# A change to a kernel

A Trainium2 kernel in raw Bass. Each change is traced through the code before it is run; then its result is given, and at the end why.

## The inputs

From the reference program:

~~~python
kernel_name = 'mk_dlrm_tower_d1_rec_r8_8ceab6'
~~~

The reference program's inputs, by name, type and shape:

~~~text
dense_ctx: float32 [512, 16]
ids: int32 [512, 27]
tbl_0: float32 [1250, 128]
tbl_1: float32 [1250, 128]
tbl_2: float32 [1000, 128]
tbl_3: float32 [1000, 128]
tbl_4: float32 [125000, 128]
tbl_5: float32 [12500, 128]
tbl_6: float32 [1000, 128]
tbl_7: float32 [1000, 128]
tbl_8: float32 [1250, 128]
tbl_9: float32 [12500, 128]
tbl_10: float32 [1000, 128]
tbl_11: float32 [1000, 128]
tbl_12: float32 [12500, 128]
tbl_13: float32 [1250, 128]
tbl_14: float32 [12500, 128]
tbl_15: float32 [1000, 128]
tbl_16: float32 [12500, 128]
tbl_17: float32 [12500, 128]
tbl_18: float32 [1000, 128]
tbl_19: float32 [1250, 128]
tbl_20: float32 [1250, 128]
tbl_21: float32 [1000, 128]
tbl_22: float32 [12500, 128]
tbl_23: float32 [1250, 128]
tbl_24: float32 [12500, 128]
tbl_25: float32 [1000, 128]
tbl_26: float32 [1250, 128]
W_top1: float32 [367, 512]
b_top1: float32 [512]
W_top2: float32 [512, 256]
b_top2: float32 [256]
W_top3: float32 [256, 1]
~~~

## The kernel

This version passes the check below.

~~~python
import numpy as np
TABLE_ROWS = [1250, 1250, 1000, 1000, 125000, 12500, 1000, 1000, 1250, 12500, 1000, 1000, 12500, 1250,
              12500, 1000, 12500, 12500, 1000, 1250, 1250, 1000, 12500, 1250, 12500, 1000, 1250]
FEATURES = len(TABLE_ROWS)
BATCH, EMBED, DENSE, HID1, HID2 = 512, 128, 16, 512, 256
PICKED_ROWS = 1000
PICKED = [f for f, rows in enumerate(TABLE_ROWS) if rows == PICKED_ROWS][:7]
FETCHED = [f for f in range(FEATURES) if f not in PICKED]
SLOTS = FETCHED + PICKED
PICKS = len(PICKED)
QUAD = 32
GROUP = 32
GROUPS = BATCH // GROUP
PER_FETCH = 128 // GROUP
FETCHES = len(FETCHED) // PER_FETCH
TILE = 128
TILES = BATCH // TILE
GROUPS_PER_TILE = TILE // GROUP
SET = 4
SETS = GROUP // SET
STEPS = 7
PICK_K = 125
PICK_CHUNKS = PICKED_ROWS // PICK_K
CHUNKS1, CHUNKS2 = HID1 // 128, HID2 // 128
RAW_RING = 6
TABLE_RING = 3
def plan():
    order = []
    for n in range(PICKS):
        order.append(("pick", n))
        if n >= 1:
            order.append(("turn", n - 1))
    turned = PICKS - 1
    after = []
    for g in range(GROUPS):
        while turned < GROUPS and turned <= g + max(1, 6 - g // 2):
            order.append(("turn", turned))
            turned += 1
        order.append(("dots", g))
        if after:
            order.append(after.pop(0))
        if g % GROUPS_PER_TILE == GROUPS_PER_TILE - 1:
            t = g // GROUPS_PER_TILE
            after += [("layer1", t), ("layer2", t), ("layer3", t)]
    return order + after
def build(nc, table, fetch_ids, fetch_base, pick_ids, pick_tables, pick_rows, dense, w1, b1, w2, b2, w3, y):
    import concourse.bass as bass
    from concourse import mybir
    from contextlib import ExitStack
    F32, F32R, I32 = mybir.dt.float32, mybir.dt.float32r, mybir.dt.int32
    ALU, ACT = mybir.AluOpType, mybir.ActivationFunctionType
    ctx = ExitStack()
    with ctx:
        def sb(name, shape, dt=F32):
            return ctx.enter_context(nc.sbuf_tensor(name, shape, dt))
        def pb(name, shape):
            return ctx.enter_context(nc.psum_tensor(name, shape, F32))
        def sem(name):
            return ctx.enter_context(nc.semaphore(name))
        ids_sb = sb("ids_sb", [128, GROUPS * FETCHES], I32)
        base_sb = sb("base_sb", [128, GROUPS * FETCHES], I32)
        rows_sb = sb("rows_sb", [128, GROUPS * FETCHES], I32)
        raw = sb("raw", [128, RAW_RING, FETCHES, EMBED])
        pick_ids_sb = sb("pick_ids_sb", [128, PICKS, BATCH], I32)
        pick_rows_sb = sb("pick_rows_sb", [128, PICK_CHUNKS])
        tab = sb("tab", [128, TABLE_RING, PICK_CHUNKS * EMBED])
        tab_hi = sb("tab_hi", [128, TABLE_RING, PICK_CHUNKS * EMBED], F32R)
        tab_lo = sb("tab_lo", [128, TABLE_RING, PICK_CHUNKS * EMBED], F32R)
        onehot = sb("onehot", [128, PICK_CHUNKS, BATCH], F32R)
        emb = sb("emb", [128, BATCH, QUAD])
        dots = sb("dots", [128, STEPS, BATCH])
        w1_sb = sb("w1_sb", [128, STEPS, HID1])
        w2_sb = sb("w2_sb", [128, CHUNKS1, HID2])
        w3_sb = sb("w3_sb", [128, CHUNKS2])
        b1_sb = sb("b1_sb", [128, CHUNKS1])
        b2_sb = sb("b2_sb", [128, CHUNKS2])
        ident = sb("ident", [128, 128])
        h1 = sb("h1", [128, CHUNKS1, TILE])
        h2 = sb("h2", [128, CHUNKS2, TILE])
        y_sb = sb("y_sb", [1, BATCH])
        turn_ps = pb("turn_ps", [128, 2, 512])
        dots_ps = pb("dots_ps", [128, 4, 512])
        acc_ps = pb("acc_ps", [128, 2, 512])
        ids_in = sem("ids_in")
        rows_ready = sem("rows_ready")
        ident_ready = sem("ident_ready")
        raw_in = [sem(f"raw_in{r}") for r in range(RAW_RING)]
        pick_rows_in = sem("pick_rows_in")
        pick_ids_in = [sem(f"pick_ids_in{n}") for n in range(PICKS)]
        tab_in = [sem(f"tab_in{r}") for r in range(TABLE_RING)]
        hi_ready = sem("hi_ready")
        lo_ready = sem("lo_ready")
        onehot_ready = sem("onehot_ready")
        onehot_used = sem("onehot_used")
        pick_out = sem("pick_out")
        turned_a = sem("turned_a")
        turned_b = sem("turned_b")
        turn_out_a = sem("turn_out_a")
        turn_out_b = sem("turn_out_b")
        pad_zero = sem("pad_zero")
        dense_zero = sem("dense_zero")
        dense_in = sem("dense_in")
        w1_in = sem("w1_in")
        w23_in = sem("w23_in")
        dotted = sem("dotted")
        dots_out_act = sem("dots_out_act")
        dots_out_dve = sem("dots_out_dve")
        layer1_a = sem("layer1_a")
        layer1_b = sem("layer1_b")
        h1_a = sem("h1_a")
        h1_b = sem("h1_b")
        layer2_done = sem("layer2_done")
        h2_ready = sem("h2_ready")
        layer3_done = sem("layer3_done")
        y_ready = sem("y_ready")
        y_written = sem("y_written")
        FIRST_FETCHES = 3
        order = plan()
        COLS = SET * FEATURES
        def turn_out(engine_copy, g, bank):
            a, b = (0, FIRST_FETCHES) if bank == 0 else (FIRST_FETCHES, FETCHES)
            src = turn_ps[:, bank, 0:(b - a) * 128].rearrange("p (f s) -> p f s", s=GROUP)
            dst = emb[:, g * GROUP:(g + 1) * GROUP, PER_FETCH * a:PER_FETCH * b].rearrange("p s f -> p f s")
            return engine_copy(dst, src)
        def dots_out(engine_copy, g, s):
            half = 2 * (g % 2)
            for c in range(4):
                n = STEPS if c < 3 else FEATURES - 3 * STEPS
                src = dots_ps[QUAD * s:QUAD * (s + 1), half:half + 2, 0:4 * COLS].rearrange(
                    "p b (q x) -> p b q x", q=4)[:, :, :, FEATURES * s + STEPS * c:FEATURES * s + STEPS * c + n]
                dst = dots[QUAD * c:QUAD * (c + 1), 0:n, g * GROUP:(g + 1) * GROUP].rearrange(
                    "p t (b q s) -> p b q t s", b=2, q=4)[:, :, :, :, s]
                last = engine_copy(dst, src)
            return last
        block = ctx.enter_context(nc.Block())
        @block.sync
        def _(sp):
            sp.dma_start(ids_sb[:, :], fetch_ids).then_inc(ids_in, 16)
            sp.dma_start(base_sb[:, :], fetch_base).then_inc(ids_in, 16)
            sp.dma_start(pick_rows_sb[:, :], pick_rows).then_inc(pick_rows_in, 16)
            for n in range(PICKS):
                sp.dma_start(pick_ids_sb[:, n, :], pick_ids[n:n + 1, :].broadcast_to([128, BATCH])).then_inc(pick_ids_in[n], 16)
                if n >= TABLE_RING:
                    sp.wait_ge(lo_ready, n - TABLE_RING + 1)
                    sp.wait_ge(hi_ready, n - TABLE_RING + 1)
                rows = pick_tables[n].rearrange("(p c) d -> p (c d)", c=PICK_CHUNKS)
                sp.dma_start(tab[0:120, n % TABLE_RING, :], rows[0:120, :]).then_inc(tab_in[n % TABLE_RING], 16)
                sp.dma_start(tab[120:PICK_K, n % TABLE_RING, :], rows[120:PICK_K, :]).then_inc(tab_in[n % TABLE_RING], 16)
                if n == 2:
                    sp.dma_start(w1_sb[:, :, :], w1).then_inc(w1_in, 16)
            sp.dma_start(w2_sb[:, :, :], w2.rearrange("(c p) n -> p c n", p=128)).then_inc(w23_in, 16)
            sp.dma_start(w3_sb[:, :], w3).then_inc(w23_in, 16)
            sp.dma_start(b1_sb[:, :], b1).then_inc(w23_in, 16)
            sp.dma_start(b2_sb[:, :], b2).then_inc(w23_in, 16)
            sp.wait_ge(dense_zero, 1)
            sp.dma_start(dots[3 * QUAD:3 * QUAD + DENSE, STEPS - 1, :], dense).then_inc(dense_in, 16)
            sp.wait_ge(y_ready, TILES)
            sp.dma_start(y, y_sb[:, :]).then_inc(y_written, 16)
            sp.wait_ge(y_written, 16)
        @block.gpsimd
        def _(pool):
            nc.gpsimd.memset(ident[:, :], 0.0).then_inc(ident_ready, 1)
            pool.wait_ge(ident_ready, 1)
            nc.gpsimd.affine_select(out=ident[:, :], in_=ident[:, :], compare_op=ALU.not_equal, fill=1.0, base=0,
                                    pattern=[[-1, 128]], channel_multiplier=1).then_inc(ident_ready, 1)
            nc.gpsimd.memset(emb[:, :, FEATURES:QUAD], 0.0).then_inc(pad_zero, 1)
            pool.wait_ge(rows_ready, 1)
            for g in range(GROUPS):
                if g >= RAW_RING:
                    pool.wait_ge(turned_b, g - RAW_RING + 1)
                for k in range(FETCHES):
                    at = g * FETCHES + k
                    pool.indirect_dma_start(raw[:, g % RAW_RING, k, :], None, table,
                                            bass.IndirectOffsetOnAxis(rows_sb[:, at:at + 1], 0)).then_inc(
                                                raw_in[g % RAW_RING], 16)
        @block.vector
        def _(dve):
            dve.wait_ge(ids_in, 32)
            nc.vector.tensor_tensor(rows_sb[:, :], ids_sb[:, :], base_sb[:, :], ALU.add).then_inc(rows_ready, 1)
            nc.vector.memset(dots[3 * QUAD:4 * QUAD, STEPS - 1, :], 0.0).then_inc(dense_zero, 1)
            dve.wait_ge(pick_rows_in, 16)
            for kind, n in order:
                if kind == "pick":
                    dve.wait_ge(pick_ids_in[n], 16)
                    for c in range(PICK_CHUNKS):
                        if n >= 1:
                            dve.wait_ge(onehot_used, (n - 1) * PICK_CHUNKS + c + 1)
                        nc.vector.tensor_scalar(onehot[0:PICK_K, c, :], pick_ids_sb[0:PICK_K, n, :],
                                                pick_rows_sb[0:PICK_K, c:c + 1], None, ALU.is_equal).then_inc(onehot_ready, 1)
                        if c == 0:
                            dve.wait_ge(hi_ready, n + 1)
                            dve.wait_ge(tab_in[n % TABLE_RING], 32 * (n // TABLE_RING + 1))
                            if n >= TABLE_RING:
                                dve.wait_ge(onehot_used, PICK_CHUNKS * (n - TABLE_RING + 1))
                            nc.vector.tensor_tensor(tab_lo[0:PICK_K, n % TABLE_RING, :], tab[0:PICK_K, n % TABLE_RING, :],
                                                    tab_hi[0:PICK_K, n % TABLE_RING, :].bitcast(F32), ALU.subtract).then_inc(lo_ready, 1)
                elif kind == "dots":
                    dve.wait_ge(dotted, n + 1)
                    dots_out(nc.vector.tensor_copy, n, 2)
                    dots_out(nc.vector.tensor_copy, n, 3).then_inc(dots_out_dve, 1)
                elif kind == "layer1":
                    if n == 0:
                        dve.wait_ge(w23_in, 64)
                    if n >= 1:
                        dve.wait_ge(layer2_done, n)
                    dve.wait_ge(layer1_b, n + 1)
                    for m in (2, 3):
                        last = nc.vector.tensor_scalar(h1[:, m, :], acc_ps[:, 1, 128 * (m - 2):128 * (m - 1)],
                                                       b1_sb[:, m:m + 1], 0.0, ALU.add, ALU.max)
                    last.then_inc(h1_b, 1)
        @block.scalar
        def _(act):
            def high_half(n):
                act.wait_ge(tab_in[n % TABLE_RING], 32 * (n // TABLE_RING + 1))
                if n >= TABLE_RING:
                    act.wait_ge(onehot_used, PICK_CHUNKS * (n - TABLE_RING + 1))
                nc.scalar.copy(tab_hi[0:PICK_K, n % TABLE_RING, :], tab[0:PICK_K, n % TABLE_RING, :]).then_inc(hi_ready, 1)
            for kind, n in order:
                if kind == "pick":
                    if n == 0:
                        high_half(0)
                    if n + 1 < PICKS:
                        high_half(n + 1)
                    if n >= 1:
                        act.wait_ge(onehot_used, PICK_CHUNKS * n)
                        nc.scalar.copy(emb[:, :, len(FETCHED) + n - 1], acc_ps[:, (n - 1) % 2, :]).then_inc(pick_out, 1)
                elif kind == "turn":
                    act.wait_ge(turned_a, n + 1)
                    turn_out(nc.scalar.copy, n, 0).then_inc(turn_out_a, 1)
                    act.wait_ge(turned_b, n + 1)
                    turn_out(nc.scalar.copy, n, 1).then_inc(turn_out_b, 1)
                    if n == PICKS - 2:
                        act.wait_ge(onehot_used, PICK_CHUNKS * PICKS)
                        nc.scalar.copy(emb[:, :, FEATURES - 1], acc_ps[:, (PICKS - 1) % 2, :]).then_inc(pick_out, 1)
                elif kind == "dots":
                    act.wait_ge(dotted, n + 1)
                    dots_out(nc.scalar.copy, n, 0)
                    dots_out(nc.scalar.copy, n, 1).then_inc(dots_out_act, 1)
                elif kind == "layer1":
                    if n == 0:
                        act.wait_ge(w23_in, 64)
                    if n >= 1:
                        act.wait_ge(layer2_done, n)
                    act.wait_ge(layer1_a, n + 1)
                    for m in (0, 1):
                        last = nc.scalar.activation(h1[:, m, :], acc_ps[:, 0, 128 * m:128 * (m + 1)], ACT.Relu,
                                                    bias=b1_sb[:, m:m + 1])
                    last.then_inc(h1_a, 1)
                elif kind == "layer2":
                    if n >= 1:
                        act.wait_ge(layer3_done, n)
                    act.wait_ge(layer2_done, n + 1)
                    for m in range(CHUNKS2):
                        last = nc.scalar.activation(h2[:, m, :], acc_ps[:, 0, 128 * m:128 * (m + 1)], ACT.Relu,
                                                    bias=b2_sb[:, m:m + 1])
                    last.then_inc(h2_ready, 1)
                else:
                    act.wait_ge(layer3_done, n + 1)
                    nc.scalar.copy(y_sb[:, n * TILE:(n + 1) * TILE], acc_ps[0:1, 1, 0:TILE]).then_inc(y_ready, 1)
        @block.tensor
        def _(pe):
            for kind, n in order:
                if kind == "pick":
                    pe.wait_ge(hi_ready, n + 1)
                    pe.wait_ge(lo_ready, n + 1)
                    if n >= 2:
                        pe.wait_ge(pick_out, n - 1)
                    for c in range(PICK_CHUNKS):
                        pe.wait_ge(onehot_ready, n * PICK_CHUNKS + c + 1)
                        nc.tensor.matmul(acc_ps[:, n % 2, :], tab_hi[0:PICK_K, n % TABLE_RING, EMBED * c:EMBED * (c + 1)],
                                         onehot[0:PICK_K, c, :], start=c == 0, stop=False)
                        last = nc.tensor.matmul(acc_ps[:, n % 2, :], tab_lo[0:PICK_K, n % TABLE_RING, EMBED * c:EMBED * (c + 1)],
                                                onehot[0:PICK_K, c, :], start=False, stop=c == PICK_CHUNKS - 1)
                        last.then_inc(onehot_used, 1)
                elif kind == "turn":
                    if n == 0:
                        pe.wait_ge(ident_ready, 2)
                    pe.wait_ge(raw_in[n % RAW_RING], 16 * FETCHES * (n // RAW_RING + 1))
                    if n >= 1:
                        pe.wait_ge(turn_out_a, n)
                    for k in range(FETCHES):
                        if k == FIRST_FETCHES and n >= 1:
                            pe.wait_ge(turn_out_b, n)
                        bank, at = (0, k) if k < FIRST_FETCHES else (1, k - FIRST_FETCHES)
                        last = nc.tensor.transpose(turn_ps[:, bank, 128 * at:128 * (at + 1)], raw[:, n % RAW_RING, k, :], ident[:, :])
                        if k == FIRST_FETCHES - 1:
                            last.then_inc(turned_a, 1)
                    last.then_inc(turned_b, 1)
                elif kind == "dots":
                    if n == 0:
                        pe.wait_ge(pad_zero, 1)
                        pe.wait_ge(pick_out, PICKS)
                    pe.wait_ge(turn_out_a, n + 1)
                    pe.wait_ge(turn_out_b, n + 1)
                    if n >= 2:
                        pe.wait_ge(dots_out_act, n - 1)
                        pe.wait_ge(dots_out_dve, n - 1)
                    for q in range(SETS):
                        at = n * GROUP + SET * q
                        bank = 2 * (n % 2) + q // 4
                        last = nc.tensor.matmul(dots_ps[:, bank, COLS * (q % 4):COLS * (q % 4 + 1)],
                                                emb[:, at:at + SET, :].rearrange("p s f -> p (s f)"),
                                                emb[:, at:at + SET, 0:FEATURES], start=True, stop=True)
                    last.then_inc(dotted, 1)
                elif kind == "layer1":
                    done = GROUPS_PER_TILE * (n + 1)
                    pe.wait_ge(dots_out_act, done)
                    pe.wait_ge(dots_out_dve, done)
                    if n == 0:
                        pe.wait_ge(w1_in, 16)
                        pe.wait_ge(dense_in, 16)
                    if n >= 1:
                        pe.wait_ge(h2_ready, n)
                        pe.wait_ge(y_ready, n)
                    for m in range(CHUNKS1):
                        for t in range(STEPS):
                            last = nc.tensor.matmul(acc_ps[:, m // 2, 128 * (m % 2):128 * (m % 2 + 1)],
                                                    w1_sb[:, t, 128 * m:128 * (m + 1)], dots[:, t, n * TILE:(n + 1) * TILE],
                                                    start=t == 0, stop=t == STEPS - 1)
                        if m == 1:
                            last.then_inc(layer1_a, 1)
                    last.then_inc(layer1_b, 1)
                elif kind == "layer2":
                    pe.wait_ge(h1_a, n + 1)
                    pe.wait_ge(h1_b, n + 1)
                    if n == 0:
                        pe.wait_ge(w23_in, 64)
                    for m in range(CHUNKS2):
                        for k in range(CHUNKS1):
                            last = nc.tensor.matmul(acc_ps[:, 0, 128 * m:128 * (m + 1)], w2_sb[:, k, 128 * m:128 * (m + 1)],
                                                    h1[:, k, :], start=k == 0, stop=k == CHUNKS1 - 1)
                    last.then_inc(layer2_done, 1)
                else:
                    pe.wait_ge(h2_ready, n + 1)
                    for k in range(CHUNKS2):
                        last = nc.tensor.matmul(acc_ps[0:1, 1, 0:TILE], w3_sb[:, k:k + 1], h2[:, k, :],
                                                start=k == 0, stop=k == CHUNKS2 - 1)
                    last.then_inc(layer3_done, 1)
def kernel(**inputs):
    import concourse.bacc as bacc
    from concourse import mybir
    from concourse.bass_utils import run_bass_kernel_spmd
    tables = [np.ascontiguousarray(inputs[f"tbl_{f}"]) for f in range(FEATURES)]
    ids = np.ascontiguousarray(inputs["ids"])
    fetch_ids = ids[:, FETCHED].reshape(GROUPS, GROUP, FETCHES, PER_FETCH).transpose(3, 1, 0, 2).reshape(128, -1)
    starts = np.concatenate([[0], np.cumsum([TABLE_ROWS[f] for f in FETCHED])[:-1]]).astype(np.int32)
    base = np.broadcast_to(starts.reshape(1, 1, FETCHES, PER_FETCH), (GROUPS, GROUP, FETCHES, PER_FETCH))
    pick_rows = np.arange(PICK_K * PICK_CHUNKS, dtype=np.float32).reshape(PICK_K, PICK_CHUNKS)
    pick_rows = np.concatenate([pick_rows, np.zeros((128 - PICK_K, PICK_CHUNKS), np.float32)])
    W1 = np.ascontiguousarray(inputs["W_top1"])
    w1 = np.zeros((4, QUAD, STEPS, HID1), W1.dtype)
    for j in range(1, FEATURES):
        for i in range(j):
            lo, hi = sorted((SLOTS[i], SLOTS[j]))
            w1[j // STEPS, i, j % STEPS] = W1[hi * (hi - 1) // 2 + lo]
    w1[3, 0:DENSE, STEPS - 1] = W1[FEATURES * (FEATURES - 1) // 2:]
    arrays = {
        "table": np.concatenate([tables[f] for f in FETCHED]),
        "fetch_ids": fetch_ids,
        "fetch_base": base.transpose(3, 1, 0, 2).reshape(128, -1),
        "pick_ids": ids[:, PICKED].T,
        **{f"pick_table{n}": tables[f] for n, f in enumerate(PICKED)},
        "pick_rows": pick_rows,
        "dense": inputs["dense_ctx"].T,
        "w1": w1.reshape(128, STEPS, HID1),
        "b1": inputs["b_top1"].reshape(CHUNKS1, 128).T,
        "w2": inputs["W_top2"],
        "b2": inputs["b_top2"].reshape(CHUNKS2, 128).T,
        "w3": inputs["W_top3"].reshape(CHUNKS2, 128).T,
    }
    arrays = {k: np.ascontiguousarray(a) for k, a in arrays.items()}
    nc = bacc.Bacc("TRN2", target_bir_lowering=False, num_devices=1)
    ap = {k: nc.dram_tensor(f"in_{k}", a.shape, mybir.dt.from_np(a.dtype), kind="ExternalInput").ap() for k, a in arrays.items()}
    y = nc.dram_tensor("out_y", (1, BATCH), mybir.dt.float32, kind="ExternalOutput").ap()
    build(nc, ap["table"], ap["fetch_ids"], ap["fetch_base"], ap["pick_ids"], [ap[f"pick_table{n}"] for n in range(PICKS)],
          ap["pick_rows"], ap["dense"], ap["w1"], ap["b1"], ap["w2"], ap["b2"], ap["w3"], y)
    r = run_bass_kernel_spmd(nc, [{f"in_{k}": a for k, a in arrays.items()}], core_ids=[0])
    return r.results[0]["out_y"].reshape(BATCH, 1)
~~~

## The check

Each version is built for the chip and then run in the instruction-level simulator with its race detector on. The run must end, and the outputs must be finite and agree with the reference within bounds. A version can fail by a data race, a semaphore race, a deadlock, NaN or inf, wrong values, a read of memory that it has not written, or a refusal by the build. The simulator fills memory that was never written with NaN and refuses most reads of bytes that still belong to an earlier tile.

## Change 1, to the kernel above

~~~diff
--- before.py
+++ after.py
@@ -18,7 +18,14 @@
 GROUPS_PER_TILE = TILE // GROUP
 SET = 4
 SETS = GROUP // SET
-STEPS = 7
+BLOCK = 9
+BLOCKS = FEATURES // BLOCK
+PLACES = 2 * BLOCK - 1
+QUAD_PLACES = [(0, 5), (5, 8), (8, 13), (13, PLACES)]
+STEPS = max(b - a for a, b in QUAD_PLACES)
+DENSE_QUAD, DENSE_STEP = 3, STEPS - 1
+WARM_UPS = 16
+TURNED_BEFORE = [5, 5, 6, 6, 8, 9, 9, 9, 11, 12, 12, 13, 15, 15, 15, 15]
 PICK_K = 125
 PICK_CHUNKS = PICKED_ROWS // PICK_K
 CHUNKS1, CHUNKS2 = HID1 // 128, HID2 // 128
@@ -33,7 +40,7 @@
     turned = PICKS - 1
     after = []
     for g in range(GROUPS):
-        while turned < GROUPS and turned <= g + max(1, 6 - g // 2):
+        while turned <= TURNED_BEFORE[g]:
             order.append(("turn", turned))
             turned += 1
         order.append(("dots", g))
@@ -43,7 +50,7 @@
             t = g // GROUPS_PER_TILE
             after += [("layer1", t), ("layer2", t), ("layer3", t)]
     return order + after
-def build(nc, table, fetch_ids, fetch_base, pick_ids, pick_tables, pick_rows, dense, w1, b1, w2, b2, w3, y):
+def build(nc, table, fetch_ids, pick_ids, pick_tables, pick_rows, dense, w1, b1, w2, b2, w3, y):
     import concourse.bass as bass
     from concourse import mybir
     from contextlib import ExitStack
@@ -57,8 +64,7 @@
             return ctx.enter_context(nc.psum_tensor(name, shape, F32))
         def sem(name):
             return ctx.enter_context(nc.semaphore(name))
-        ids_sb = sb("ids_sb", [128, GROUPS * FETCHES], I32)
-        base_sb = sb("base_sb", [128, GROUPS * FETCHES], I32)
+        ids_sb = sb("ids_sb", [128, 2, GROUPS * FETCHES], I32)
         rows_sb = sb("rows_sb", [128, GROUPS * FETCHES], I32)
         raw = sb("raw", [128, RAW_RING, FETCHES, EMBED])
         pick_ids_sb = sb("pick_ids_sb", [128, PICKS, BATCH], I32)
@@ -124,28 +130,31 @@
             return engine_copy(dst, src)
         def dots_out(engine_copy, g, s):
             half = 2 * (g % 2)
-            for c in range(4):
-                n = STEPS if c < 3 else FEATURES - 3 * STEPS
-                src = dots_ps[QUAD * s:QUAD * (s + 1), half:half + 2, 0:4 * COLS].rearrange(
-                    "p b (q x) -> p b q x", q=4)[:, :, :, FEATURES * s + STEPS * c:FEATURES * s + STEPS * c + n]
-                dst = dots[QUAD * c:QUAD * (c + 1), 0:n, g * GROUP:(g + 1) * GROUP].rearrange(
-                    "p t (b q s) -> p b q t s", b=2, q=4)[:, :, :, :, s]
-                last = engine_copy(dst, src)
+            for block in reversed(range(BLOCKS)):
+                rows = QUAD if block == BLOCKS - 1 else BLOCK * (block + 1)
+                for c, (k0, k1) in enumerate(QUAD_PLACES):
+                    j = FEATURES * s + (BLOCK * block + 1 + k0) % FEATURES
+                    src = dots_ps[QUAD * s:QUAD * s + rows, half:half + 2, 0:4 * COLS].rearrange(
+                        "p b (q x) -> p b q x", q=4)[:, :, :, j:j + k1 - k0]
+                    dst = dots[QUAD * c:QUAD * c + rows, 0:k1 - k0, g * GROUP:(g + 1) * GROUP].rearrange(
+                        "p t (b q s) -> p b q t s", b=2, q=4)[:, :, :, :, s]
+                    last = engine_copy(dst, src)
             return last
+        def load_table(queue, n):
+            rows = pick_tables[n].rearrange("(p c) d -> p (c d)", c=PICK_CHUNKS)
+            queue.dma_start(tab[0:120, n % TABLE_RING, :], rows[0:120, :]).then_inc(tab_in[n % TABLE_RING], 16)
+            queue.dma_start(tab[120:PICK_K, n % TABLE_RING, :], rows[120:PICK_K, :]).then_inc(tab_in[n % TABLE_RING], 16)
         block = ctx.enter_context(nc.Block())
         @block.sync
         def _(sp):
-            sp.dma_start(ids_sb[:, :], fetch_ids).then_inc(ids_in, 16)
-            sp.dma_start(base_sb[:, :], fetch_base).then_inc(ids_in, 16)
+            sp.dma_start(ids_sb[:, :, :], fetch_ids.rearrange("i p n -> p i n")).then_inc(ids_in, 16)
             sp.dma_start(pick_rows_sb[:, :], pick_rows).then_inc(pick_rows_in, 16)
             for n in range(PICKS):
                 sp.dma_start(pick_ids_sb[:, n, :], pick_ids[n:n + 1, :].broadcast_to([128, BATCH])).then_inc(pick_ids_in[n], 16)
                 if n >= TABLE_RING:
                     sp.wait_ge(lo_ready, n - TABLE_RING + 1)
                     sp.wait_ge(hi_ready, n - TABLE_RING + 1)
-                rows = pick_tables[n].rearrange("(p c) d -> p (c d)", c=PICK_CHUNKS)
-                sp.dma_start(tab[0:120, n % TABLE_RING, :], rows[0:120, :]).then_inc(tab_in[n % TABLE_RING], 16)
-                sp.dma_start(tab[120:PICK_K, n % TABLE_RING, :], rows[120:PICK_K, :]).then_inc(tab_in[n % TABLE_RING], 16)
+                    load_table(sp, n)
                 if n == 2:
                     sp.dma_start(w1_sb[:, :, :], w1).then_inc(w1_in, 16)
             sp.dma_start(w2_sb[:, :, :], w2.rearrange("(c p) n -> p c n", p=128)).then_inc(w23_in, 16)
@@ -153,7 +162,7 @@
             sp.dma_start(b1_sb[:, :], b1).then_inc(w23_in, 16)
             sp.dma_start(b2_sb[:, :], b2).then_inc(w23_in, 16)
             sp.wait_ge(dense_zero, 1)
-            sp.dma_start(dots[3 * QUAD:3 * QUAD + DENSE, STEPS - 1, :], dense).then_inc(dense_in, 16)
+            sp.dma_start(dots[DENSE_QUAD * QUAD:DENSE_QUAD * QUAD + DENSE, DENSE_STEP, :], dense).then_inc(dense_in, 16)
             sp.wait_ge(y_ready, TILES)
             sp.dma_start(y, y_sb[:, :]).then_inc(y_written, 16)
             sp.wait_ge(y_written, 16)
@@ -163,7 +172,6 @@
             pool.wait_ge(ident_ready, 1)
             nc.gpsimd.affine_select(out=ident[:, :], in_=ident[:, :], compare_op=ALU.not_equal, fill=1.0, base=0,
                                     pattern=[[-1, 128]], channel_multiplier=1).then_inc(ident_ready, 1)
-            nc.gpsimd.memset(emb[:, :, FEATURES:QUAD], 0.0).then_inc(pad_zero, 1)
             pool.wait_ge(rows_ready, 1)
             for g in range(GROUPS):
                 if g >= RAW_RING:
@@ -175,9 +183,9 @@
                                                 raw_in[g % RAW_RING], 16)
         @block.vector
         def _(dve):
-            dve.wait_ge(ids_in, 32)
-            nc.vector.tensor_tensor(rows_sb[:, :], ids_sb[:, :], base_sb[:, :], ALU.add).then_inc(rows_ready, 1)
-            nc.vector.memset(dots[3 * QUAD:4 * QUAD, STEPS - 1, :], 0.0).then_inc(dense_zero, 1)
+            nc.vector.memset(emb[:, :, FEATURES:QUAD], 0.0).then_inc(pad_zero, 1)
+            dve.wait_ge(ids_in, 16)
+            nc.vector.tensor_tensor(rows_sb[:, :], ids_sb[:, 0, :], ids_sb[:, 1, :], ALU.add).then_inc(rows_ready, 1)
             dve.wait_ge(pick_rows_in, 16)
             for kind, n in order:
                 if kind == "pick":
@@ -187,13 +195,18 @@
                             dve.wait_ge(onehot_used, (n - 1) * PICK_CHUNKS + c + 1)
                         nc.vector.tensor_scalar(onehot[0:PICK_K, c, :], pick_ids_sb[0:PICK_K, n, :],
                                                 pick_rows_sb[0:PICK_K, c:c + 1], None, ALU.is_equal).then_inc(onehot_ready, 1)
-                        if c == 0:
+                        if c == (PICK_CHUNKS - 1 if n == 0 else 0):
                             dve.wait_ge(hi_ready, n + 1)
                             dve.wait_ge(tab_in[n % TABLE_RING], 32 * (n // TABLE_RING + 1))
                             if n >= TABLE_RING:
                                 dve.wait_ge(onehot_used, PICK_CHUNKS * (n - TABLE_RING + 1))
                             nc.vector.tensor_tensor(tab_lo[0:PICK_K, n % TABLE_RING, :], tab[0:PICK_K, n % TABLE_RING, :],
                                                     tab_hi[0:PICK_K, n % TABLE_RING, :].bitcast(F32), ALU.subtract).then_inc(lo_ready, 1)
+                    if n == 0:
+                        for c, (k0, k1) in enumerate(QUAD_PLACES):
+                            if k1 - k0 < STEPS:
+                                last = nc.vector.memset(dots[QUAD * c:QUAD * (c + 1), k1 - k0:STEPS, :], 0.0)
+                        last.then_inc(dense_zero, 1)
                 elif kind == "dots":
                     dve.wait_ge(dotted, n + 1)
                     dots_out(nc.vector.tensor_copy, n, 2)
@@ -210,6 +223,8 @@
                     last.then_inc(h1_b, 1)
         @block.scalar
         def _(act):
+            for n in range(TABLE_RING):
+                load_table(act, n)
             def high_half(n):
                 act.wait_ge(tab_in[n % TABLE_RING], 32 * (n // TABLE_RING + 1))
                 if n >= TABLE_RING:
@@ -259,22 +274,31 @@
                     nc.scalar.copy(y_sb[:, n * TILE:(n + 1) * TILE], acc_ps[0:1, 1, 0:TILE]).then_inc(y_ready, 1)
         @block.tensor
         def _(pe):
+            pe.wait_ge(ident_ready, 2)
+            for _ in range(WARM_UPS):
+                nc.tensor.matmul(turn_ps[:, 1, 0:128], ident[:, :], ident[:, :], start=True, stop=True)
             for kind, n in order:
                 if kind == "pick":
                     pe.wait_ge(hi_ready, n + 1)
-                    pe.wait_ge(lo_ready, n + 1)
+                    if n >= 1:
+                        pe.wait_ge(lo_ready, n + 1)
                     if n >= 2:
                         pe.wait_ge(pick_out, n - 1)
-                    for c in range(PICK_CHUNKS):
-                        pe.wait_ge(onehot_ready, n * PICK_CHUNKS + c + 1)
-                        nc.tensor.matmul(acc_ps[:, n % 2, :], tab_hi[0:PICK_K, n % TABLE_RING, EMBED * c:EMBED * (c + 1)],
-                                         onehot[0:PICK_K, c, :], start=c == 0, stop=False)
-                        last = nc.tensor.matmul(acc_ps[:, n % 2, :], tab_lo[0:PICK_K, n % TABLE_RING, EMBED * c:EMBED * (c + 1)],
-                                                onehot[0:PICK_K, c, :], start=False, stop=c == PICK_CHUNKS - 1)
-                        last.then_inc(onehot_used, 1)
+                    passes = [[(tab_hi, c)] for c in range(PICK_CHUNKS)] + [[(tab_lo, c)] for c in range(PICK_CHUNKS)]
+                    if n >= 1:
+                        passes = [[(tab_hi, c), (tab_lo, c)] for c in range(PICK_CHUNKS)]
+                    for products in passes:
+                        for part, c in products:
+                            if part is tab_hi:
+                                pe.wait_ge(onehot_ready, n * PICK_CHUNKS + c + 1)
+                            elif n == 0 and c == 0:
+                                pe.wait_ge(lo_ready, 1)
+                            last = nc.tensor.matmul(acc_ps[:, n % 2, :], part[0:PICK_K, n % TABLE_RING, EMBED * c:EMBED * (c + 1)],
+                                                    onehot[0:PICK_K, c, :], start=part is tab_hi and c == 0,
+                                                    stop=part is tab_lo and c == PICK_CHUNKS - 1)
+                        if part is tab_lo:
+                            last.then_inc(onehot_used, 1)
                 elif kind == "turn":
-                    if n == 0:
-                        pe.wait_ge(ident_ready, 2)
                     pe.wait_ge(raw_in[n % RAW_RING], 16 * FETCHES * (n // RAW_RING + 1))
                     if n >= 1:
                         pe.wait_ge(turn_out_a, n)
@@ -349,15 +373,17 @@
     pick_rows = np.concatenate([pick_rows, np.zeros((128 - PICK_K, PICK_CHUNKS), np.float32)])
     W1 = np.ascontiguousarray(inputs["W_top1"])
     w1 = np.zeros((4, QUAD, STEPS, HID1), W1.dtype)
-    for j in range(1, FEATURES):
-        for i in range(j):
-            lo, hi = sorted((SLOTS[i], SLOTS[j]))
-            w1[j // STEPS, i, j % STEPS] = W1[hi * (hi - 1) // 2 + lo]
-    w1[3, 0:DENSE, STEPS - 1] = W1[FEATURES * (FEATURES - 1) // 2:]
+    for i in range(FEATURES):
+        for c, (k0, k1) in enumerate(QUAD_PLACES):
+            for k in range(k0, k1):
+                j = (i // BLOCK * BLOCK + 1 + k) % FEATURES
+                if j // BLOCK != i // BLOCK or j > i:
+                    lo, hi = sorted((SLOTS[i], SLOTS[j]))
+                    w1[c, i, k - k0] = W1[hi * (hi - 1) // 2 + lo]
+    w1[DENSE_QUAD, 0:DENSE, DENSE_STEP] = W1[FEATURES * (FEATURES - 1) // 2:]
     arrays = {
         "table": np.concatenate([tables[f] for f in FETCHED]),
-        "fetch_ids": fetch_ids,
-        "fetch_base": base.transpose(3, 1, 0, 2).reshape(128, -1),
+        "fetch_ids": np.stack([fetch_ids, base.transpose(3, 1, 0, 2).reshape(128, -1)]),
         "pick_ids": ids[:, PICKED].T,
         **{f"pick_table{n}": tables[f] for n, f in enumerate(PICKED)},
         "pick_rows": pick_rows,
@@ -372,7 +398,7 @@
     nc = bacc.Bacc("TRN2", target_bir_lowering=False, num_devices=1)
     ap = {k: nc.dram_tensor(f"in_{k}", a.shape, mybir.dt.from_np(a.dtype), kind="ExternalInput").ap() for k, a in arrays.items()}
     y = nc.dram_tensor("out_y", (1, BATCH), mybir.dt.float32, kind="ExternalOutput").ap()
-    build(nc, ap["table"], ap["fetch_ids"], ap["fetch_base"], ap["pick_ids"], [ap[f"pick_table{n}"] for n in range(PICKS)],
+    build(nc, ap["table"], ap["fetch_ids"], ap["pick_ids"], [ap[f"pick_table{n}"] for n in range(PICKS)],
           ap["pick_rows"], ap["dense"], ap["w1"], ap["b1"], ap["w2"], ap["b2"], ap["w3"], y)
     r = run_bass_kernel_spmd(nc, [{f"in_{k}": a for k, a in arrays.items()}], core_ids=[0])
     return r.results[0]["out_y"].reshape(BATCH, 1)
~~~

### Trace

1. The diff, hunk by hunk.
   - Constants: `STEPS` now comes from `QUAD_PLACES`, alongside `DENSE_QUAD`, `DENSE_STEP`, `WARM_UPS` and `TURNED_BEFORE`.
   - `plan()`: the turn lead is taken from `TURNED_BEFORE`.
   - `build` signature and `ids_sb`: ids and bases share one `[128, 2, 80]` tensor, with one DMA and `ids_in` at 16.
   - `dots_out`: 3 blocks times 4 quads, with partial row counts and overlapping destinations.
   - `load_table`: tables 0..2 move to the ACT queue, 3..6 stay on SP.
   - Dense DMA: goes to quad 3, step 4.
   - The `emb` pad memset moves from Pool to DVE (`pad_zero`).
   - DVE: `tab_lo` for n=0 is made at c=7; the `dots` memsets and `dense_zero` follow pick 0.
   - PE: 16 warm-up matmuls into `turn_ps` bank 1; pick 0 runs all hi products and then all lo products.
   - Host: new `w1` layout and stacked `fetch_ids`.

2. Constants. `BLOCK`=9, `BLOCKS`=3, `PLACES`=17. Widths are 5, 3, 5 and 4, so `STEPS`=5. `w1_sb`, `dots` and the host array all use `STEPS`. `dots` and `w1_sb` shrink, so space falls.

3. Does each source run stay inside its 27 columns? The start is `(BLOCK * block + 1 + k0) % FEATURES`.
   - Block 0: 1..5, 6..8, 9..13, 14..17.
   - Block 1: 10..14, 15..17, 18..22, 23..26.
   - Block 2: 19..23, 24..26, then 27%27=0..4, then 32%27=5..8.
   
   No run crosses 27. For s=3 the largest column is 81+26=107 < `COLS`=108. The split at 8 puts block 2's wrap on a run boundary, which closes it.

4. Does every unordered pair get its weight once? Row i of block b covers columns 9b+1..9b+17, that is its own block without its first member, then the whole next block. In its own block the weight is kept only for `j > i`; the first member is never larger than i, so omitting it loses nothing. Cross-block rows cover (0,1), (1,2) and (2,0), each once. Total: 3·36+3·81=351=27·26/2. Sample: i=20, k=8 gives j=27%27=0 in quad 2, step 0; the device puts column 0 there for block 2. The product is symmetric in i and j, and `sorted((SLOTS[i], SLOTS[j]))` selects the row. Values agree.

5. Which copy ends in each row? `reversed(range(BLOCKS))` gives block 2 with 32 rows, block 1 with 18, block 0 with 9. Final rows: 0..8 from block 0, 9..17 from block 1, 18..31 from block 2. That matches the host's `i // BLOCK`. All starts are multiples of 32 and the patterns have the partition plus three dimensions (2, 4, up to 5), like the former copies in rank.

6. Are those overlapping writes a race? Block 1's copy for quad 0 overwrites rows 0..17 written four instructions earlier on the same engine, with no semaphore. The Trainium skill's PSUM page says the ScalarE and VectorE queues are strict FIFO, and its VectorE page says a next op does not normally start until the pipe empties, while warning that this does not make a read after write safe. Here nothing reads between the writes: each copy reads `dots_ps` and writes `dots`. The single increment on the last copy already has to stand for earlier copies of the same call. At least three other copies separate each overlapping pair. The ordering of plain write after write is not stated outright for ScalarE, so a small doubt remains.

7. Is all of `dots` written before layer 1? Quad 0 and quad 2 have five steps from the copies. Quad 1 has 0..2 and a memset of 3..4; quad 3 has 0..3 and a memset of 4. The DMA into quad 3, step 4, rows 96..111 follows `sp.wait_ge(dense_zero, 1)`, whose increment is on the c=3 memset, the very bytes the DMA covers. PE waits `dense_in` 16 and `dots_out_dve` 4, the latter from DVE instructions after both memsets. Copies never touch step 4 of quad 3. `w1[DENSE_QUAD, 0:DENSE, DENSE_STEP]` matches and `w1` has zeros elsewhere.

8. PSUM banks in dots. ACT reads quadrants 0 and 1 and DVE reads 2 and 3; row counts of 9, 18 and 32 stay in the quadrant. PE returns to a half only after both `dots_out` counts reach n-1. For n=2 both must be 1. No bank and quadrant is shared.

9. Table loads. ACT issues six DMAs for n=0..2 without waits into unused slots; `tab_in[r]` reaches 32 each. SP at n=3 waits `lo_ready`≥1 and `hi_ready`≥1; both producers waited `tab_in[0]`≥32 first, so the new increments towards 64 cannot meet the old wait. Slot 0's two readers are finished. For n=6, `lo_ready`≥4 and `hi_ready`≥4 do the same towards 96. HWDGE from ACT is legal. The two DMAs per slot are waited for by their full total.

10. Pick 0. DVE writes onehot 0..7 without a reuse wait, then waits `hi_ready` 1 and `tab_in[0]` 32, and makes `tab_lo`. PE consumes hi chunks 0..7 on `onehot_ready` 1..8, waits `lo_ready` 1, then runs lo chunks, incrementing `onehot_used` 1..8. DVE needs `onehot_used` 1 only for pick 1, after `lo_ready` 1: no cycle. When `onehot_used` is c+1, both hi c and lo c have finished, since matmuls complete in program order. `start` is true only for hi c=0 and `stop` only for lo c=7, so one accumulation group stays in bank 0 of `acc_ps`. Later picks keep the pairwise order; pick 1 waits `lo_ready` 2, produced after its onehot c=0, which needs only `onehot_used` 1. ACT's copy at pick 1 waits `onehot_used` 8, the end of both parts.

11. Warm-ups. `pe.wait_ge(ident_ready, 2)` precedes them, so `ident` is complete, and it covers the removed wait at turn 0. They write `turn_ps` bank 1 while no reader exists; ACT first reads it after `turned_b` 1, which follows PE's own transposes. Does a leftover of the warm-ups accumulate? The fp32 transposes here overwrite: the Trainium skill's PSUM page says this for narrow elements only, but turns reuse the same columns in every later group. Closed.

12. Plan. Picks give turns 0..5. `TURNED_BEFORE` then extends to 6 at g=2, 8 at g=4, 9 at g=5, 11 at g=8, 12 at g=9, 13 at g=11 and 15 at g=12. Every entry is at least g, and all 16 turns are placed once. The last pick is copied at turn 5, giving `pick_out` 7 before dots 0. The raw ring: group 6 waits `turned_b` 1, group 15 waits 10, both earlier in PE's order than the turns that need them. DVE, ACT and PE walk the same list, so likely no cycle forms.

13. Ids and the pad. `fetch_ids` is `[2, 128, 80]`, rearranged to `[128, 2, 80]`; one DMA gives 16, and DVE waits 16 before adding indices 0 and 1. The pad memset on DVE covers columns 27..31, disjoint from ACT's columns 0..26, and PE waits `pad_zero` 1 before dots 0. The local name `block` inside `dots_out` does not disturb the outer block.

14. Weighing: counts, coverage, weights and waits close. The riskiest access is the overlapping write in `dots_out`; `for block in reversed(range(BLOCKS))` on one in-order queue, with completion only on the last copy, closes it. The forecast is a pass, with the remaining doubt on whether same-engine write after write is accepted.

Verdict before the run: it passes the check (chance of passing: 83 in 100).

### Result

The version failed with a data race.

~~~text
RaceCondition: Single-core race (core 0)
WRITE(dots) without proper synchronization with prior op WRITE(dots) which is DVE instruction #68, but this WRITE is only synchronized with DVE instructions through #67.
Prior Instruction I-490 : DVE TensorCopy wait:S[dotted]>=1 out=[dt.float32@dots_set+2:[[2560, 32], [4, 8], [512, 5]]] in=[dt.float32@dots_ps_set+131145:[[2048, 32], [512, 2], [108, 4], [1, 5]]] 
Current Instruction I-494 : DVE TensorCopy out=[dt.float32@dots_set+2:[[2560, 18], [4, 8], [512, 5]]] in=[dt.float32@dots_ps_set+131136:[[2048, 18], [512, 2], [108, 4], [1, 5]]] 
~~~

## Trying a fix

Step 6 names this pair: I-494, block 1's 18 rows, rewrites rows that I-490, block 2's 32 rows, wrote, and DVE is synchronized only through #67, not #68. Queue order is no completion. Each later block needs a counted wait, on DVE and likewise on ACT, whose copies overlap alike.

~~~diff
--- before.py
+++ after.py
@@ -121,4 +121,6 @@
         y_ready = sem("y_ready")
         y_written = sem("y_written")
+        laid_act = sem("laid_act")
+        laid_dve = sem("laid_dve")
         FIRST_FETCHES = 3
         order = plan()
@@ -129,7 +131,9 @@
             dst = emb[:, g * GROUP:(g + 1) * GROUP, PER_FETCH * a:PER_FETCH * b].rearrange("p s f -> p f s")
             return engine_copy(dst, src)
-        def dots_out(engine_copy, g, s):
+        def dots_out(engine, engine_copy, laid, g, s):
             half = 2 * (g % 2)
-            for block in reversed(range(BLOCKS)):
+            for at, block in enumerate(reversed(range(BLOCKS))):
+                if at >= 1:
+                    engine.wait_ge(laid, (BLOCKS - 1) * (2 * g + s % 2) + at)
                 rows = QUAD if block == BLOCKS - 1 else BLOCK * (block + 1)
                 for c, (k0, k1) in enumerate(QUAD_PLACES):
@@ -140,4 +144,6 @@
                         "p t (b q s) -> p b q t s", b=2, q=4)[:, :, :, :, s]
                     last = engine_copy(dst, src)
+                if at < BLOCKS - 1:
+                    last.then_inc(laid, 1)
             return last
         def load_table(queue, n):
@@ -210,6 +216,6 @@
                 elif kind == "dots":
                     dve.wait_ge(dotted, n + 1)
-                    dots_out(nc.vector.tensor_copy, n, 2)
-                    dots_out(nc.vector.tensor_copy, n, 3).then_inc(dots_out_dve, 1)
+                    dots_out(dve, nc.vector.tensor_copy, laid_dve, n, 2)
+                    dots_out(dve, nc.vector.tensor_copy, laid_dve, n, 3).then_inc(dots_out_dve, 1)
                 elif kind == "layer1":
                     if n == 0:
@@ -250,6 +256,6 @@
                 elif kind == "dots":
                     act.wait_ge(dotted, n + 1)
-                    dots_out(nc.scalar.copy, n, 0)
-                    dots_out(nc.scalar.copy, n, 1).then_inc(dots_out_act, 1)
+                    dots_out(act, nc.scalar.copy, laid_act, n, 0)
+                    dots_out(act, nc.scalar.copy, laid_act, n, 1).then_inc(dots_out_act, 1)
                 elif kind == "layer1":
                     if n == 0:
~~~

Each of the first two blocks of a call ends in one increment, and the next block waits for it, so every rewritten row has landed. Calls are numbered `2 * g + s % 2` with two increments each, so the last wait asks for 64 of 64. A miscount would deadlock; both engines take their `s` values in rising order. Different `s` and `g` touch different columns. The remaining risk is a later fault behind this one. Chance of passing: 91 in 100.

The patched version passed the check.

The run confirms that waits between blocks in `dots_out` clear the race, though the patched version was not run on a chip. The patch cures the fault and keeps the change. It also orders one block's last copy before the next block's first, though these write different quads. "A miscount would deadlock" holds only for a count too high; one too low would leave the race. No run tested the ACT waits alone.

## Why change 1 failed

The deciding rule comes from the message: two DVE copies that write the same bytes need proper synchronization between them, a wait or an explicit drain. Formerly each copy had its own quad, sample and group, so none overwrote another. Harm on a chip is not shown here: the Trainium skill's VectorE page measured a stale same-engine read after write, which one intervening DVE op removed, and no version here was run on a chip to try these writes.

The trace in hindsight. Step 6 went wrong. It found the exact pair, "overwrites rows 0..17 written four instructions earlier on the same engine, with no semaphore", and then let FIFO issue stand for completion. It also took "nothing reads between the writes" as enough, though a write after a write is itself a conflicting pair.

The printed code showed the difference. The single increment on the last copy serves PE as a later consumer and orders nothing between copies. Between DVE's last pick instruction and I-494 the only wait is on `dotted`, which PE raises for group 0 before any copy of `dots_out`. Elsewhere the kernel does wait on its own engine: Pool waits `ident_ready` between its memset and its `affine_select`.

Step 14 repeated the error by calling "one in-order queue, with completion only on the last copy" the closing line. Step 5's final row ownership is the intended result; in the failing version it rested on that unproved order, and in the patched version the waits supply it. Steps 3 and 10 hold.

To carry over. When a change makes VectorE or ScalarE instructions overwrite bytes that earlier instructions on that engine wrote, look for a semaphore wait covering the earlier write; under this check, queue order and intervening instructions did not order two such VectorE writes.
